# A change to a kernel

A Trainium2 kernel in raw Bass. Each change is traced through the code before it is run; then its result is given, and at the end why.

## The inputs

From the reference program:

~~~python
kernel_name = 'mk_macaron_d2_jaxref_r8_72b3ab'
~~~

The reference program's inputs, by name, type and shape:

~~~text
L0_attn_x: float32 [2, 1024, 256]
L0_attn_Wk: float32 [256, 256]
L0_attn_Wv: float32 [256, 256]
L0_attn_Wo: float32 [256, 256]
L0_attn_ln_gamma: float32 [256]
L0_attn_ln_beta: float32 [256]
L0_ffn_w_gate_router: float32 [8, 256]
L0_ffn_w_gate_proj: float32 [8, 96, 256]
L0_ffn_w_up_proj: float32 [8, 96, 256]
L0_ffn_w_down_proj: float32 [8, 256, 96]
L1_attn_wq_a: float32 [256, 64]
L1_attn_q_a_norm_w: float32 [64]
L1_attn_wq_b: float32 [64, 2048]
L1_attn_wkv_a: float32 [256, 128]
L1_attn_kv_a_norm_w: float32 [64]
L1_attn_wkv_b: float32 [64, 2048]
L1_attn_wo: float32 [1024, 256]
L1_ffn_gate_w: float32 [64, 256]
L1_ffn_w_gate: float32 [64, 176, 256]
L1_ffn_w_up: float32 [64, 176, 256]
L1_ffn_w_down: float32 [64, 256, 176]
L1_ffn_sh_gate: float32 [352, 256]
L1_ffn_sh_up: float32 [352, 256]
L1_ffn_sh_down: float32 [256, 352]
~~~

## The kernel

This version passes the check below. Parts that the changes do not touch are left out, as marked.

~~~python
from contextlib import ExitStack
import concourse.bass as bass
import numpy as np
from concourse import mybir
from concourse.alu_op_type import AluOpType as ALU
F32 = mybir.dt.float32
F32R = mybir.dt.float32r
BF16 = mybir.dt.bfloat16
U32 = mybir.dt.uint32
I32 = mybir.dt.int32
ACT = mybir.ActivationFunctionType
AX = mybir.AxisListType.X
P = 128
BATCH, SEQ, D = 2, 1024, 256
TOKENS = BATCH * SEQ
TILES = TOKENS // P
DK = D // P
GT = 4
GROUPS = TILES // GT
GW = GT * P
# ... lines 21 to 28 left out
E1, F1, K1, FS = 64, 176, 6, 352
CAP = 2 * ((TOKENS * K1 + E1 - 1) // E1)
CT = CAP // P
FA, FB = P, F1 - P
UB = 64
FBM = UB + FB
SLOTS = E1 * CAP
SHARED = [(0, 128), (128, 128), (256, 96)]
NH, NOPE, ROPE, RANK, VD = 16, 64, 64, 64, 64
# ... lines 38 to 40 left out
    def __init__(self, eng, sem, base=0):
        self.eng, self.sem, self.base, self.n = eng, sem, base, 0
# ... lines 43 to 49 left out
def wait_apart(eng, sem, value, core):
    eng.wait_ge(sem, value)
# ... lines 52 to 62 left out
def previous(par, nth):
    return nth if par else nth - 1
def following(par, nth):
    return nth + 1 if par else nth
# ... lines 67 to 75 left out
        sb = lambda name, shape, dt=F32: ctx.enter_context(nc.sbuf_tensor(name, shape, dt))
# ... lines 77 to 92 left out
        def sem(name):
            own.append(self.nc.alloc_semaphore(f"{prefix}_{name}"))
            return own[-1]
        ctx.callback(over)
        return sem
class Norm:
    BANKS = (6, 7)
    def __init__(self, core, ctx, name, sem, src, scale=None, shift=None, keep_xt=True, buffers=1):
        nc = core.nc
        self.core, self.src, self.scale, self.shift, self.keep_xt = core, src, scale, shift, keep_xt
        sb = lambda n, shape, dt=F32: ctx.enter_context(nc.sbuf_tensor(f"{name}_{n}", shape, dt))
# ... lines 104 to 109 left out
        self.xt = sb("xt", [P, DK, TOKENS]) if keep_xt else None
# ... lines 111 to 115 left out
        self.turned = sem("xn_turned")
# ... lines 117 to 137 left out
    def tensor(self, pe, g, banks_free=None, par=0):
# ... lines 139 to 145 left out
        last.then_inc(self.turned, 1)
    def scalar_copies(self, act, g, xg_free=None):
        act.wait_ge(self.turned, g + 1)
        for s, v in xg_free or []:
            act.wait_ge(s, v)
        def copy(dst, k):
            if self.scale is None:
                return act.copy(dst, self.core.bank[self.BANKS[k]][:, :])
            return act.activation(dst, self.core.bank[self.BANKS[k]][:, :], ACT.Identity,
                                  bias=self.shift[:, k:k + 1], scale=self.scale[:, k:k + 1])
# ... lines 156 to 168 left out
        block = ctx.enter_context(nc.Block())
        @block.sync
        def _(sp):
            x = io["x"].rearrange("(t p) d -> p t d", p=P)
            for q in range(4):
                sp.dma_start(core.X[:, 4 * q:4 * q + 4, :], x[:, 4 * q:4 * q + 4, :]).then_inc(loaded, 16)
            sp.dma_start(core.ident[:, :], io["ident"]).then_inc(loaded, 16)
            sp.wait_ge(loaded, 80)
        @block.vector
        def _(dve):
            dve.memset(core.zero[:, :], 0.0)
            dve.memset(core.eps[:, 0:1], LN_EPS)
            dve.memset(core.eps[:, 1:2], RMS_EPS)
# ... lines 182 to 189 left out
        block = ctx.enter_context(nc.Block())
        @block.sync
        def _(sp):
            out = core.io["out"].rearrange("(t p) d -> p t d", p=P)
            for q in range(4):
                sp.dma_start(out[:, 4 * q:4 * q + 4, :], core.X[:, 4 * q:4 * q + 4, :]).then_inc(stored, 16)
            sp.wait_ge(stored, 64)
def small_moe_stage(core, name, clear=False):
    nc, io, X, B = core.nc, core.io, core.X, core.bank
    ROUTE = 10
    with ExitStack() as ctx:
        sb = lambda n, shape, dt=F32: ctx.enter_context(nc.sbuf_tensor(f"{name}_{n}", shape, dt))
        sem = core.semaphores(ctx, f"{name}")
# ... lines 203 to 217 left out
        weight = sb("weight", [P, GT, E0])
        silu = sb("silu", [F0, 2, GW])
        hidden = sb("hidden", [F0, 2, GW])
# ... lines 221 to 227 left out
        hidden_done = sem("hidden_done")
        down_mm = sem("down_mm")
        added = sem("added")
        block = ctx.enter_context(nc.Block())
        @block.sync
        def _(sp):
            for dst, src in ((w_router, "l0_router"), (w_gate, "l0_gate"), (w_up, "l0_up"),
                             (w_down, "l0_down"), (iota, "iota8")):
                sp.dma_start(dst[:], io[src]).then_inc(weights_in, 16)
            if clear:
                clear_slots(core, sp)
        @block.tensor
        def _(pe):
# ... lines 241 to 249 left out
            def gate_up(g, e):
                pe.wait_ge(hidden_done, E0 * g + e + 1)
                for w, b in ((w_gate, B[2 * (e % 2)]), (w_up, B[2 * (e % 2) + 1])):
                    for k in range(DK):
                        last = pe.matmul(b[0:F0, :], w[:, k, e, :], norm.xt[:, k, bass.ds(GW * g, GW)],
                                         start=(k == 0), stop=(k == DK - 1))
                last.then_inc(gate_up_mm, 1)
            def down(g, e):
                pe.wait_ge(hidden_done, E0 * g + e + 3)
                pe.wait_ge(added, E0 * g + e + 1)
                for j in range(GT):
                    last = pe.matmul(B[4 + j // 2][:, (j % 2) * D:(j % 2 + 1) * D],
                                     hidden[:, e % 2, j * P:(j + 1) * P], w_down[:, e, :], start=True, stop=True)
                last.then_inc(down_mm, 1)
# ... lines 264 to 276 left out
        def _(act):
            def group(g, last_group):
# ... lines 279 to 282 left out
                for e in range(E0):
                    act.wait_ge(gate_up_mm, E0 * g + e + 1)
                    act.activation(silu[:, e % 2, :], B[2 * (e % 2)][0:F0, :], ACT.Silu).then_inc(silu_done, 1)
# ... lines 286 to 291 left out
        def _(dve):
# ... lines 293 to 320 left out
            def gated(g, e):
                dve.wait_ge(silu_done, E0 * g + e + 1)
                dve.tensor_tensor(hidden[:, e % 2, :], silu[:, e % 2, :], B[2 * (e % 2) + 1][0:F0, :],
                                  ALU.mult).then_inc(hidden_done, 1)
            def add(g, e):
                dve.wait_ge(down_mm, E0 * g + e + 1)
# ... lines 327 to 340 left out
            dve.sem_inc(hidden_done, 2)
            dve.sem_inc(added, 1)
# ... lines 343 to 354 left out
def ttt_project(core, keys, v_dram):
    nc, io, B = core.nc, core.io, core.bank
    with ExitStack() as ctx:
        sb = lambda n, shape, dt=F32: ctx.enter_context(nc.sbuf_tensor(f"ttt_{n}", shape, dt))
        sem = core.semaphores(ctx, "ttt")
# ... lines 360 to 374 left out
        block = ctx.enter_context(nc.Block())
        @block.sync
        def _(sp):
            for dst, src in ((w_k, "ttt_k"), (w_k_rot, "ttt_k_rot"), (w_v, "ttt_v"), (cos, "cos_a"), (sin, "sin_a")):
                sp.dma_start(dst[:], io[src]).then_inc(weights_in, 16)
            sp.sem_inc(values_out, 16)
            out = v_dram.rearrange("(t p) d -> p t d", p=P)
            with sp.Fori(0, GROUPS) as g:
                sp.wait_ge(values_read, g + 2)
                sp.dma_start(out[:, bass.ds(GT * g, GT), :], values[:, :, :]).then_inc(values_out, 16)
            sp.wait_ge(values_out, 16 * GROUPS + 16)
# ... lines 386 to 409 left out
        def _(act):
# ... lines 411 to 421 left out
            act.sem_inc(values_read, 1)
# ... lines 423 to 426 left out
        def _(dve):
            def group(g, last_group):
                if not last_group:
                    norm.vector(dve, g + 1, [(norm.turned, g + 1)])
                at = bass.ds(GW * g, GW)
# ... lines 432 to 438 left out
                dve.tensor_tensor(keys[:, :, at], keys[:, :, at], turned_part[:, :, :], ALU.add).then_inc(keys_done, 1)
            dve.sem_inc(products, 1)
            dve.sem_inc(keys_done, 1)
# ... lines 442 to 445 left out
def ttt_scan(core, keys, read, v_dram, z_dram):
    nc, io, B = core.nc, core.io, core.bank
    with ExitStack() as ctx:
        sb = lambda n, shape, dt=F32: ctx.enter_context(nc.sbuf_tensor(f"scan_{n}", shape, dt))
        sem = core.semaphores(ctx, "scan")
# ... lines 451 to 457 left out
        turned = sem("turned")
# ... lines 459 to 464 left out
        block = ctx.enter_context(nc.Block())
# ... lines 466 to 469 left out
        def _(sp):
            sp.dma_start(mask[:, :], io["head_mask"]).then_inc(loaded, 16)
            sp.dma_start(state[:, :, :], io["w_start"].rearrange("p (b e) -> p b e", e=DH0)).then_inc(loaded, 16)
            for bg in range(NBG):
                for h in range(HG):
                    sp.dma_start(read[h * MB:(h + 1) * MB, :, bg, :], token_rows(v_dram, bg, h)).then_inc(loaded, 16)
            sp.wait_ge(state_done, STEPS0 + 1)
            for bg in range(NBG):
                for h in range(HG):
                    sp.dma_start(token_rows(z_dram, bg, h), read[h * MB:(h + 1) * MB, :, bg, :]).then_inc(stored, 16)
            sp.wait_ge(stored, 16 * NBG * HG)
        @block.vector
        def _(dve):
            kv = keys[:, :, :].rearrange("p h (b s) -> p (h b) s", b=BATCH)
            def spread_keys(t, par):
                src = kv[:, :, bass.ds(MB * t, MB)].unsqueeze(2).to_broadcast([P, NBG, HG, MB])
                m = mask[:, :].unsqueeze(1).unsqueeze(3).to_broadcast([P, NBG, HG, MB])
                dve.tensor_tensor(k_fm[:, par, :, :, :], src, m, ALU.mult).then_inc(spread, 1)
            def step(t, par, final):
# ... lines 489 to 491 left out
                dve.tensor_tensor(error[:, :, :], z, v, ALU.subtract).then_inc(error_done, 1)
# ... lines 493 to 504 left out
            dve.sem_inc(state_done, 1)
            over_pairs(dve, STEPS0, step)
        @block.tensor
        def _(pe):
            def turn(t, par):
                pe.wait_ge(spread, t + 1)
                for bg in range(NBG):
                    last = pe.transpose(B[2 + par][:, bg * P:(bg + 1) * P],
                                        k_fm[:, par, bg, :, :].rearrange("p h s -> p (h s)"), core.ident[:, :])
                last.then_inc(turned, 1)
            def step(t, par, final):
# ... lines 516 to 532 left out
        def _(act):
            def step(t, par, final):
                act.wait_ge(turned, t + 1)
                act.activation(k_tm[:, par, :, :], B[2 + par][:, :].rearrange("p (b k) -> p b k", k=P),
                               ACT.Copy, scale=-STEP_SCALE).then_inc(k_tm_done, 1)
            over_pairs(act, STEPS0, step)
def ttt_output(core, z_dram):
    nc, io, X, B = core.nc, core.io, core.X, core.bank
    with ExitStack() as ctx:
        sb = lambda n, shape, dt=F32: ctx.enter_context(nc.sbuf_tensor(f"tout_{n}", shape, dt))
        sem = core.semaphores(ctx, "tout")
# ... lines 544 to 551 left out
        block = ctx.enter_context(nc.Block())
        @block.sync
        def _(sp):
            sp.dma_start(z[:, :, :], z_dram.rearrange("(t p) d -> p t d", p=P)).then_inc(loaded, 16)
            for dst, src in ((w_o, "ttt_o"), (gamma, "ttt_gamma"), (beta, "ttt_beta")):
                sp.dma_start(dst[:], io[src]).then_inc(loaded, 16)
# ... lines 558 to 574 left out
        def _(act):
            def group(g, last_group):
                if not last_group:
                    norm.scalar_std(act, g + 1)
                    norm.scalar_copies(act, g + 1, [(out_mm, g + 1)])
            norm.scalar_std(act, 0)
            act.wait_ge(loaded, 64)
            norm.scalar_copies(act, 0)
            over_groups(act, group)
        @block.vector
        def _(dve):
            def group(g, last_group):
                if not last_group:
                    norm.vector(dve, g + 1, [(norm.turned, g + 1)])
                dve.wait_ge(out_mm, g + 1)
                for q in range(2):
                    rows = X[:, bass.ds(GT * g + 2 * q, 2), :]
                    last = dve.tensor_tensor(rows, rows, B[q][:, :].rearrange("p (j d) -> p j d", d=D), ALU.add)
                last.then_inc(added, 1)
            dve.sem_inc(added, 1)
            dve.wait_ge(loaded, 64)
            norm.vector(dve, 0)
            over_groups(dve, group)
def big_moe_stage(core, name):
    nc = core.nc
    with ExitStack() as ctx:
        weight = ctx.enter_context(nc.sbuf_tensor(f"{name}_weight", [P, TILES, K1], F32))
        slot = ctx.enter_context(nc.sbuf_tensor(f"{name}_slot", [P, TILES, K1], U32))
        big_moe_route(core, name, weight, slot)
        big_moe_experts(core, name)
        big_moe_combine(core, name, weight, slot)
def big_moe_route(core, name, weight, slot):
    nc, io, X, B = core.nc, core.io, core.X, core.bank
# ... lines 608 to 610 left out
    NC = len(SHARED)
    with ExitStack() as ctx:
        sb = lambda n, shape, dt=F32: ctx.enter_context(nc.sbuf_tensor(f"{name}_r_{n}", shape, dt))
        sem = core.semaphores(ctx, f"{name}_r")
# ... lines 615 to 633 left out
        before = sb("before", [P, E1])
# ... lines 635 to 640 left out
        silu = sb("silu", [P, 2, GW])
        hidden = sb("hidden", [P, NC, GW])
# ... lines 643 to 649 left out
        begun = sem("begun")
# ... lines 651 to 654 left out
        hidden_done = sem("hidden_done")
        down_mm = sem("down_mm")
        added = sem("added")
        block = ctx.enter_context(nc.Block())
        @block.sync
        def _(sp):
            for dst, src in ((w_router, "l1_router"), (w_gate, "sh_gate"), (w_up, "sh_up"), (iota, "iota64"),
                             (earlier_f, "earlier")):
                sp.dma_start(dst[:], io[src]).then_inc(weights_in, 16)
            for c, (at, n) in enumerate(SHARED):
                sp.dma_start(w_down[0:n, c, :], io["sh_down"][at:at + n, :]).then_inc(weights_in, 16)
        @block.tensor
        def _(pe):
# ... lines 668 to 684 left out
            def gate_up(g, c):
                at, n = SHARED[c]
                pe.wait_ge(hidden_done, NC * g + (2 if c == 2 else 1))
                for w, b in ((w_gate, B[2 * (c % 2)]), (w_up, B[2 * (c % 2) + 1])):
                    for k in range(DK):
                        last = pe.matmul(b[0:n, :], w[:, k, at:at + n], norm.xt[:, k, bass.ds(GW * g, GW)],
                                         start=(k == 0), stop=(k == DK - 1))
                last.then_inc(gate_up_mm, 1)
            def down(g):
                pe.wait_ge(hidden_done, NC * g + NC + 1)
                pe.wait_ge(added, g + 1)
                for j in range(GT):
                    for c, (_, n) in enumerate(SHARED):
                        last = pe.matmul(B[4 + j // 2][:, (j % 2) * D:(j % 2 + 1) * D],
                                         hidden[0:n, c, j * P:(j + 1) * P], w_down[0:n, c, :],
                                         start=(c == 0), stop=(c == NC - 1))
                last.then_inc(down_mm, 1)
            def group(g, par, nth, last_group):
                scores(g)
                gate_up(g, 0)
                gate_up(g, 1)
                places(g)
                gate_up(g, 2)
                if not last_group:
                    norm.tensor(pe, g + 1, [(slots_done, g + 1)], 1 - par)
                down(g)
# ... lines 711 to 715 left out
        def _(act):
            def group(g, par, nth, last_group):
                act.wait_ge(routing, ROUTE * g + 3)
                act.activation(score[:, :, :], score[:, :, :], ACT.Exp).then_inc(exp_done, 1)
                for c, (_, n) in enumerate(SHARED):
# ... lines 721 to 723 left out
                    act.wait_ge(hidden_done, NC * g + (2 if c == 2 else 1))
                    act.activation(silu[0:n, c % 2, :], B[2 * (c % 2)][0:n, :], ACT.Silu).then_inc(silu_done, 1)
# ... lines 726 to 731 left out
        def _(dve):
            def route(g, par):
# ... lines 734 to 737 left out
                s.then(dve.tensor_tensor(score[:, :, :], score[:, :, :], top[:, :, :].to_broadcast([P, GT, E1]),
                                         ALU.subtract))
# ... lines 740 to 742 left out
                s.then(dve.tensor_tensor(score[:, :, :], score[:, :, :], inverse[:, :, :].to_broadcast([P, GT, E1]),
                                         ALU.mult), apart=core)
# ... lines 745 to 752 left out
                s.then(dve.tensor_scalar(total[:, :, :], total[:, :, :], 1e-20, 2.0, ALU.add, ALU.mult))
                s.then(dve.reciprocal(inverse[:, :, :], total[:, :, :]))
                dve.tensor_tensor(share[:, :, :], best[:, :, 0:K1], inverse[:, :, :].to_broadcast([P, GT, K1]),
                                  ALU.mult)
# ... lines 757 to 764 left out
                if not isinstance(g, int) or g > 0:
                    add(g - 1)
                dve.wait_ge(place_mm, g + 1)
                for j in range(GT):
                    at = B[7][:, j * E1:(j + 1) * E1].unsqueeze(1).to_broadcast([P, K1, E1])
                    last = dve.tensor_tensor(hot[:, j, :, :], hot[:, j, :, :], at, ALU.mult)
                s.then(last)
                s.then(dve.tensor_reduce(place[:, :, :], hot[:, :, :, :], AX, ALU.add))
                dve.scalar_tensor_tensor(slot_f[:, :, :], expert[:, :, :], float(CAP), place[:, :, :],
                                         ALU.mult, ALU.add)
                s.then(dve.tensor_scalar(late[:, :, :], place[:, :, :], float(CAP), None, ALU.is_ge))
                s.then(dve.scalar_tensor_tensor(slot_f[:, :, :], late[:, :, :], NOWHERE, slot_f[:, :, :],
                                                ALU.mult, ALU.add))
                s.then(dve.tensor_scalar(late[:, :, :], late[:, :, :], -1.0, 1.0, ALU.mult, ALU.add))
                s.then(dve.tensor_tensor(weight[:, bass.ds(GT * g, GT), :], share[:, :, :], late[:, :, :], ALU.mult))
# ... lines 780 to 787 left out
            def add(g):
                dve.wait_ge(down_mm, g + 2)
                for j in range(GT):
                    last = dve.scalar_tensor_tensor(X[:, GT * g + j, :], B[4 + j // 2][:, (j % 2) * D:(j % 2 + 1) * D],
                                                    0.5, X[:, GT * g + j, :], ALU.mult, ALU.add)
                last.then_inc(added, 1)
            def group(g, par, nth, last_group):
                route(g, par)
                dve.wait_ge(down_mm, g + 1)
                for c, (_, n) in enumerate(SHARED):
                    dve.wait_ge(silu_done, NC * g + c + 1)
                    dve.tensor_tensor(hidden[0:n, c, :], silu[0:n, c % 2, :], B[2 * (c % 2) + 1][0:n, :],
                                      ALU.mult).then_inc(hidden_done, 1)
                    if c == 0 and not last_group:
                        first = isinstance(g, int) and g == 0
                        norm.vector(dve, g + 1, [] if first else
                                    [(norm.turned, g), (scattered[1 - par], 16 * GT * K1 * previous(par, nth))],
                                    1 - par)
            dve.sem_inc(hidden_done, 1)
            dve.sem_inc(added, 1)
            dve.sem_inc(down_mm, 1)
            norm.vector(dve, 0)
            dve.memset(ones[:, :], 1.0)
            dve.memset(before[:, :], 0.0)
            dve.memset(before_b[:, :], 0.0).then_inc(carried, 1)
            dve.wait_ge(weights_in, 128)
            dve.tensor_copy(earlier[:, :], earlier_f[:, :]).then_inc(consts, 1)
            dve.wait_ge(carried, 1)
            dve.sem_inc(consts, 1)
            over_buffered_groups(dve, group)
            add(GROUPS - 1)
            dve.wait_ge(carried, 2 * GROUPS + 1)
        @block.gpsimd
        def _(pool):
            pool.wait_ge(core.cleared, 16 * E1)
            def group(g, par, nth, last_group):
                pool.wait_ge(slots_done, g + 1)
                pool.sem_inc(begun, 1)
                for j in range(GT):
                    for k in range(K1):
                        at = slot_now[par][:, j * K1 + k:j * K1 + k + 1]
                        pool.indirect_dma_start(out=core.slots_x, out_offset=bass.IndirectOffsetOnAxis(ap=at, axis=0),
                                                in_=norm.xn[par][:, j, :], in_offset=None, bounds_check=SLOTS - 1,
                                                oob_is_err=False).then_inc(scattered[par], 16)
            over_buffered_groups(pool, group)
            for par in range(2):
# ... lines 834 to 862 stand in the diff
        stored = [sem(f"stored{i}") for i in range(2)]
        block = ctx.enter_context(nc.Block())
        x_view = core.slots_x.rearrange("(e p j) d -> p e (j d)", p=P, j=CT)
        y_view = core.slots_y.rearrange("(e p j) d -> p e (j d)", p=P, j=CT)
# ... lines 867 to 878 stand in the diff
                sp.dma_start(x[par][:, :, :].rearrange("p j d -> p (j d)"), x_view[:, e, :]).then_inc(x_in[par], 16)
# ... lines 880 to 915 stand in the diff
                sp.wait_ge(stored[par], 16 * (E1 // 2) + 16)
        @block.tensor
# ... lines 918 to 1010 stand in the diff
    nc, X = core.nc, core.X
    with ExitStack() as ctx:
        sb = lambda n, shape, dt=F32: ctx.enter_context(nc.sbuf_tensor(f"{name}_c_{n}", shape, dt))
        sem = core.semaphores(ctx, f"{name}_c")
        at = [sb(f"at{i}", [P, K1], U32) for i in range(2)]
        rows = [sb(f"rows{i}", [P, K1, D]) for i in range(2)]
        begun = sem("begun")
        picked = sem("picked")
        gathered = [sem(f"gathered{i}") for i in range(2)]
        summed = sem("summed")
        block = ctx.enter_context(nc.Block())
        @block.gpsimd
        def _(pool):
            def tile(t, par, left, nth):
                pool.wait_ge(picked, t + 1)
                pool.sem_inc(begun, 1)
                for k in range(K1):
                    pool.indirect_dma_start(out=rows[par][:, k, :], out_offset=None, in_=core.slots_y,
                                            in_offset=bass.IndirectOffsetOnAxis(ap=at[par][:, k:k + 1], axis=0),
                                            bounds_check=SLOTS - 1, oob_is_err=False).then_inc(gathered[par], 16)
            with pool.Fori(0, TILES // 2) as i:
                tile(2 * i, 0, 0, i + 1)
                tile(2 * i + 1, 1, 0, i + 1)
        @block.vector
        def _(dve):
            def pick(t, par):
                dve.tensor_copy(at[par][:, :], slot[:, t, :]).then_inc(picked, 1)
            def tile(t, par, left, nth):
                dve.wait_ge(gathered[par], 16 * K1 * nth)
                for k in range(K1):
                    dve.wait_ge(summed, K1 * t + k + 1)
                    dve.scalar_tensor_tensor(X[:, t, :], rows[par][:, k, :], weight[:, t, k:k + 1], X[:, t, :],
                                             ALU.mult, ALU.add).then_inc(summed, 1)
                if not left:
                    dve.wait_ge(summed, K1 * t + K1 + 1)
                    pick(t + 2, par)
            dve.memset(rows[0][:, :, :], 0.0)
            dve.memset(rows[1][:, :, :], 0.0).then_inc(summed, 1)
            dve.wait_ge(summed, 1)
            pick(0, 0)
            pick(1, 1)
            with dve.Fori(0, TILES // 2 - 1) as i:
                tile(2 * i, 0, 0, i + 1)
                tile(2 * i + 1, 1, 0, i + 1)
            tile(TILES - 2, 0, 2, TILES // 2)
            tile(TILES - 1, 1, 1, TILES // 2)
def mla_stage(core):
    with ExitStack() as ctx:
        sb = lambda n, shape, dt=F32R: ctx.enter_context(core.nc.sbuf_tensor(f"mla_{n}", shape, dt))
# ... lines 1060 to 1069 left out
def mla_project(core, latent, keys_hi, keys_lo, q_latent):
    nc, io, X, B = core.nc, core.io, core.X, core.bank
    W = 2 * RANK + ROPE
    CHAIN = 9
    with ExitStack() as ctx:
        sb = lambda n, shape, dt=F32: ctx.enter_context(nc.sbuf_tensor(f"mlap_{n}", shape, dt))
        sem = core.semaphores(ctx, "mlap")
        norm = Norm(core, ctx, "mlap", sem, X, keep_xt=False)
        w_a = sb("w_a", [P, DK, W])
# ... lines 1079 to 1081 left out
        proj = sb("proj", [P, GT, W])
# ... lines 1083 to 1095 left out
        turned = sem("turned")
        keys_copied = sem("keys_copied")
        copied = sem("copied")
        begun = sem("begun")
        kept_hi = sem("kept_hi")
        kept = sem("kept")
        block = ctx.enter_context(nc.Block())
        @block.sync
        def _(sp):
            for dst, src in ((w_a, "mla_a"), (norm_w, "mla_norms"), (cos, "cos_k"), (sin, "sin_k")):
                sp.dma_start(dst[:], io[src]).then_inc(weights_in, 16)
        @block.tensor
        def _(pe):
            def group(g, last_group):
                pe.wait_ge(norm.xg_done, g + 1)
                pe.wait_ge(chain, CHAIN * g + 1)
                for j in range(GT):
                    for k in range(DK):
                        last = pe.matmul(B[j // 2][:, (j % 2) * D:(j % 2) * D + W],
# ... lines 1115 to 1125 left out
                last.then_inc(turned, 1)
            pe.sem_inc(turned, 1)
# ... lines 1128 to 1131 left out
        def _(act):
            def group(g, last_group):
# ... lines 1134 to 1139 left out
                act.wait_ge(turned, g + 2)
                act.copy(q_latent[:, bass.ds(GW * g, GW)], B[2][:, :])
                act.copy(keys_hi[:, bass.ds(GW * g, GW)], B[3][:, :]).then_inc(keys_copied, 1)
# ... lines 1143 to 1146 left out
        def _(pool):
            pool.sem_inc(kept, 1)
            with pool.Fori(0, GROUPS) as g:
                pool.wait_ge(chain, CHAIN * g + CHAIN + 1)
                pool.sem_inc(begun, 1)
                rows = bass.ds(GT * g, GT)
                pool.tensor_copy(latent[:, rows, 0:RANK], k_n[:, :, 0:RANK]).then_inc(kept_hi, 1)
                pool.wait_ge(kept_hi, g + 1)
                pool.sem_inc(begun, 1)
                pool.tensor_tensor(latent[:, rows, RANK:], k_n[:, :, 0:RANK], latent[:, rows, 0:RANK].bitcast(F32),
                                   ALU.subtract).then_inc(kept, 1)
            pool.wait_ge(kept, GROUPS + 1)
        @block.vector
        def _(dve):
            def group(g, last_group):
                if not last_group:
                    norm.vector(dve, g + 1, [(norm.turned, g + 1)])
                s = Steps(dve, chain, CHAIN * g + 1)
                rows = bass.ds(GT * g, GT)
                dve.wait_ge(proj_mm, g + 1)
                for q in range(2):
                    last = dve.tensor_copy(proj[:, 2 * q:2 * q + 2, :],
                                           B[q][:, :].rearrange("p (j d) -> p j d", d=D)[:, :, 0:W])
                s.then(last)
                s.then(dve.tensor_tensor(square[:, :, :], proj[:, :, 0:2 * RANK], proj[:, :, 0:2 * RANK], ALU.mult))
                s.then(dve.tensor_reduce(mean_sq[:, :, :], square[:, :, :].rearrange("p j (n r) -> p j n r", r=RANK),
                                         AX, ALU.add))
                dve.wait_ge(turned, g + 1)
# ... lines 1175 to 1177 left out
                dve.tensor_tensor(crossed[:, :, 0:half], proj[:, :, pe_at + half:pe_at + ROPE],
                                  sin[:, rows, 0:half], ALU.mult)
                dve.tensor_tensor(crossed[:, :, half:ROPE], proj[:, :, pe_at:pe_at + half],
                                  sin[:, rows, half:ROPE], ALU.mult)
                s.then(dve.tensor_tensor(k_n[:, :, RANK:], proj[:, :, pe_at:], cos[:, rows, :], ALU.mult))
# ... lines 1183 to 1185 left out
                s.then(dve.tensor_tensor(scaled[:, :, :].rearrange("p j (n r) -> p j n r", r=RANK),
                                         proj[:, :, 0:2 * RANK].rearrange("p j (n r) -> p j n r", r=RANK),
                                         inverse[:, :, :].unsqueeze(3).to_broadcast([P, GT, 2, RANK]), ALU.mult))
                wide = lambda w: w.unsqueeze(1).to_broadcast([P, GT, RANK])
                dve.tensor_tensor(k_n[:, :, 0:RANK], scaled[:, :, RANK:], wide(norm_w[:, RANK:]), ALU.mult)
                s.then(dve.tensor_tensor(q_f[:, :, :], scaled[:, :, 0:RANK], wide(norm_w[:, 0:RANK]), ALU.mult))
                s.then(dve.tensor_copy(q_n[:, :, 0:RANK].bitcast(F32R), q_f[:, :, :]))
                s.then(dve.tensor_tensor(q_n[:, :, RANK:].bitcast(F32R), q_f[:, :, :], q_n[:, :, 0:RANK], ALU.subtract))
                assert s.n == CHAIN
                dve.wait_ge(keys_copied, g + 1)
                at = bass.ds(GW * g, GW)
                dve.tensor_tensor(keys_lo[:, at], B[3][:, :], keys_hi[:, at].bitcast(F32), ALU.subtract
                                  ).then_inc(copied, 1)
            dve.sem_inc(chain, 1)
            dve.sem_inc(copied, 1)
# ... lines 1201 to 1203 left out
def mla_absorb(core, q_weight, q_swapped, o_weight):
    nc, io, B = core.nc, core.io, core.bank
    with ExitStack() as ctx:
        sb = lambda n, shape, dt=F32: ctx.enter_context(nc.sbuf_tensor(f"mlab_{n}", shape, dt))
        sem = core.semaphores(ctx, "mlab")
# ... lines 1209 to 1212 left out
        weight = sb("weight", [P, NH, RANK + ROPE])
# ... lines 1214 to 1219 left out
        block = ctx.enter_context(nc.Block())
        @block.sync
        def _(sp):
            for dst, src in ((w_q[:], "mla_q_nope"), (w_k[:], "mla_k"), (w_v[:], "mla_v"), (w_o[:], "mla_o"),
                             (weight[0:RANK, :, RANK:], "mla_q_pe"), (weight[RANK:, :, RANK:], "mla_q_pe"),
                             (swapped[0:RANK], "mla_q_pe_swapped"), (swapped[RANK:], "mla_q_pe_swapped")):
                sp.dma_start(dst, io[src]).then_inc(loaded, 16)
        @block.tensor
        def _(pe):
            pe.wait_ge(loaded, 128)
            for h in range(NH):
                last = pe.matmul(B[h // 8][:, (h % 8) * RANK:(h % 8 + 1) * RANK], w_q[:, h, :], w_k[:, h, :],
                                 start=True, stop=True)
            last.then_inc(q_mm, 1)
            for h in range(NH):
                rows = slice(0, RANK) if h % 2 == 0 else slice(RANK, 2 * RANK)
                last = pe.matmul(B[2 + h // 4][rows, (h // 2 % 2) * D:(h // 2 % 2 + 1) * D], w_v[:, h, :], w_o[:, h, :],
                                 start=True, stop=True)
            last.then_inc(o_mm, 1)
        @block.vector
        def _(dve):
            dve.wait_ge(loaded, 128)
            dve.wait_ge(q_mm, 1)
            for q in range(2):
                last = dve.tensor_copy(weight[:, 8 * q:8 * q + 8, 0:RANK],
# ... lines 1245 to 1247 left out
            dve.tensor_copy(q_weight[0][:], weight[:])
            dve.tensor_copy(q_swapped[0][:], swapped[:]).then_inc(hi_done, 1)
            dve.wait_ge(hi_done, 1)
            dve.tensor_tensor(q_weight[1][:], weight[:], q_weight[0][:].bitcast(F32), ALU.subtract)
            dve.tensor_tensor(q_swapped[1][:], swapped[:], q_swapped[0][:].bitcast(F32), ALU.subtract)
        @block.scalar
        def _(act):
            act.wait_ge(o_mm, 1)
            for q in range(4):
                act.copy(o_weight[:, 2 * q:2 * q + 2, :], B[2 + q][:, :].rearrange("p (h d) -> p h d", d=D))
def mla_attend(core, latent, keys_hi, keys_lo, q_latent, q_weight, q_swapped, o_weight):
    nc, io, X, B = core.nc, core.io, core.X, core.bank
# ... lines 1260 to 1263 left out
    with ExitStack() as ctx:
        sb = lambda n, shape, dt=F32: ctx.enter_context(nc.sbuf_tensor(f"att_{n}", shape, dt))
        sem = core.semaphores(ctx, "att")
# ... lines 1267 to 1287 left out
        zeroed = sem("zeroed")
        begun = sem("begun")
# ... lines 1290 to 1301 left out
        turned = [sem(f"turned{q}") for q in range(2)]
# ... lines 1303 to 1315 left out
        block = ctx.enter_context(nc.Block())
# ... lines 1317 to 1329 left out
        def _(sp):
            sp.dma_start(cos[:, :], io["cos_q"]).then_inc(loaded, 16)
            sp.dma_start(sin[:, :], io["sin_q"]).then_inc(loaded, 16)
        @block.tensor
        def _(pe):
# ... lines 1335 to 1346 left out
            def scores(b, hh, par, j):
# ... lines 1348 to 1350 left out
                at = slice(j * P, (j + 1) * P)
                passes = ((query_hi[par], keys_hi), (query_hi[par], keys_lo), (query_lo[par], keys_hi))
# ... lines 1353 to 1357 left out
            def turn(hh, j):
                u = GT * hh + j
                pe.wait_ge(exp_done, u + 3)
                for q in range(2):
                    pe.wait_ge(lo_done[q], u + 1)
                    for c in range(4):
                        last = pe.transpose(B[4 + q][:, c * P:(c + 1) * P],
                                            probs[j % 2][:, (4 * q + c) * P:(4 * q + c + 1) * P], core.ident[:, :])
                    last.then_inc(turned[q], 1)
# ... lines 1367 to 1429 left out
            pe.sem_inc(query_mm, 2)
            pe.sem_inc(average_mm, 2)
            pe.sem_inc(back_mm, 1)
            over_blocks(pe, block_of_queries)
        @block.scalar
        def _(act):
            def read_cross(hh):
                act.wait_ge(cross_mm, hh + 1)
                act.wait_ge(query_done, hh + 1)
                act.copy(crossed[:, :], B[7][:, :]).then_inc(cross_read, 1)
            def read_query(hh):
                act.wait_ge(query_mm, hh + 3)
                act.copy(raw[:, :], B[7][:, :]).then_inc(query_read, 1)
# ... lines 1443 to 1446 left out
            def read_average(hh):
                act.wait_ge(average_mm, hh + 3)
                act.wait_ge(back_mm, hh + 1)
                act.copy(average[:, :], B[6][:, :]).then_inc(average_read, 1)
            def block_of_queries(n, b, half):
# ... lines 1452 to 1456 left out
                def head(h, hh, par, stage):
                    act.wait_ge(average_mm, hh + 1)
                    for j in range(GT):
                        for q in range(2):
                            act.wait_ge(turned[q], GT * hh + j + 1)
# ... lines 1462 to 1475 left out
                for j in range(GT):
                    act.wait_ge(out_turned, GT * n + j + 1)
                    act.copy(turned_heads[:, 0:4, :], B[4][:, :].rearrange("p (c k) -> p c k", k=P)).then_inc(out_act, 1)
            act.sem_inc(exp_done, 2)
            act.sem_inc(average_read, 1)
            over_blocks(act, block_of_queries)
        @block.gpsimd
        def _(pool):
            def after(sem, value):
                pool.wait_ge(sem, value)
                pool.sem_inc(begun, 1)
# ... lines 1487 to 1492 left out
            def rotate(hh, par, half):
                at = bass.ds(GW * half, GW)
# ... lines 1495 to 1499 left out
                pool.sem_inc(begun, 1)
# ... lines 1501 to 1518 left out
            last.then_inc(zeroed, 1)
            pool.wait_ge(zeroed, 1)
            pool.wait_ge(loaded, 32)
            pool.sem_inc(query_done, 1)
            over_blocks(pool, block_of_queries)
        @block.vector
        def _(dve):
            def maxima(hh, j):
# ... lines 1527 to 1530 left out
                dve.tensor_scalar(bias[:, j % 2:j % 2 + 1], top[:, j % 2:j % 2 + 1], -SM_SCALE, None,
                                  ALU.mult).then_inc(bias_done, 1)
# ... lines 1533 to 1543 left out
            def block_of_queries(n, b, half):
                maxima(NH * n, 0)
                maxima(NH * n, 1)
                def head(h, hh, par, stage):
                    for j in range(GT):
# ... lines 1549 to 1552 left out
                        for q in range(2):
                            rows = (slice(None), slice(4 * q, 4 * q + 4), slice(j * P, (j + 1) * P))
                            dve.wait_ge(hi_done[q], GT * hh + j + 1)
                            dve.tensor_tensor(turned_lo[par][rows], B[4 + q][:, :].rearrange("p (c k) -> p c k", k=P),
                                              turned_hi[par][rows].bitcast(F32), ALU.subtract).then_inc(lo_done[q], 1)
# ... lines 1558 to 1569 left out
            dve.sem_inc(lo_done[0], 1)
            dve.sem_inc(lo_done[1], 1)
            dve.sem_inc(heads_done, 1)
            dve.sem_inc(sum_done, 1)
            dve.sem_inc(added, 1)
# ... lines 1575 to 1579 left out
        core = Core(nc, ctx, io)
# ... lines 1581 to 1584 left out
def rope_tables():
# ... lines 1586 to 1589 left out
    two = lambda a, b: np.concatenate([a, b], axis=1)
# ... lines 1591 to 1609 left out
def laid_out(i):
    rows = lambda w: w.reshape(DK, P, *w.shape[1:]).swapaxes(0, 1)
# ... lines 1612 to 1665 left out
~~~

## The check

Each version is built for the chip and then run in the instruction-level simulator with its race detector on. The run must end, and the outputs must be finite and agree with the reference within bounds. A version can fail by a data race, a semaphore race, a deadlock, NaN or inf, wrong values, a read of memory that it has not written, or a refusal by the build. The simulator fills memory that was never written with NaN and refuses most reads of bytes that still belong to an earlier tile.

## Change 1, to the kernel above

~~~diff
--- before.py
+++ after.py
@@ -834,29 +834,47 @@
                 pool.wait_ge(scattered[par], 16 * GT * K1 * GROUPS // 2)
 def big_moe_experts(core, name):
     nc, io, B = core.nc, core.io, core.bank
+    W = 2 * FA + FBM
     with ExitStack() as ctx:
         sb = lambda n, shape, dt=F32: ctx.enter_context(nc.sbuf_tensor(f"{name}_e_{n}", shape, dt))
+        two = lambda n, shape, dt=F32: [sb(f"{n}{i}", shape, dt) for i in range(2)]
         sem = core.semaphores(ctx, f"{name}_e")
-        x = [sb(f"x{i}", [P, CT, D]) for i in range(2)]
-        w = [sb(f"w{i}", [P, DK, 2 * FA + FBM]) for i in range(2)]
-        down_a = [sb(f"down_a{i}", [P, D]) for i in range(2)]
-        down_b = [sb(f"down_b{i}", [FB, D]) for i in range(2)]
-        xt = sb("xt", [P, 2, DK, CAP])
+        x = two("x", [P, CT, D])
+        w = two("w", [P, DK, W])
+        w_hi = two("w_hi", [P, DK, W], F32R)
+        w_lo = two("w_lo", [P, DK, W], F32R)
+        rows = two("rows", [P, 2, D])
+        rows_hi = two("rows_hi", [P, 2, D], F32R)
+        rows_lo = two("rows_lo", [P, 2, D], F32R)
+        xt_hi = two("xt_hi", [P, DK, CAP], F32R)
+        xt_lo = two("xt_lo", [P, DK, CAP], F32R)
         silu_a = sb("silu_a", [P, CAP])
         silu_b = sb("silu_b", [FB, CAP])
-        hidden_a = [sb(f"hidden_a{i}", [P, CAP]) for i in range(2)]
-        hidden_b = [sb(f"hidden_b{i}", [FB, CAP]) for i in range(2)]
-        y = [sb(f"y{i}", [P, CT, D]) for i in range(2)]
+        hidden_a = two("hidden_a", [P, CAP])
+        hidden_b = two("hidden_b", [FB, CAP])
+        hidden_a_hi = two("hidden_a_hi", [P, CAP], F32R)
+        hidden_b_hi = two("hidden_b_hi", [FB, CAP], F32R)
+        hidden_a_lo = two("hidden_a_lo", [P, CAP], F32R)
+        hidden_b_lo = two("hidden_b_lo", [FB, CAP], F32R)
+        y = two("y", [P, CT, D])
+        zeroed = sem("zeroed")
         x_in = [sem(f"x_in{i}") for i in range(2)]
         w_in = [sem(f"w_in{i}") for i in range(2)]
-        down_in = [sem(f"down_in{i}") for i in range(2)]
+        rows_in = [sem(f"rows_in{i}") for i in range(2)]
+        w_hi_done = sem("w_hi_done")
+        w_lo_done = sem("w_lo_done")
+        rows_hi_done = sem("rows_hi_done")
+        rows_lo_done = sem("rows_lo_done")
+        begun = sem("begun")
         turned = sem("turned")
-        xt_act = sem("xt_act")
-        xt_dve = sem("xt_dve")
+        xt_hi_done = sem("xt_hi_done")
+        xt_lo_done = sem("xt_lo_done")
         a_mm = sem("a_mm")
         b_mm = sem("b_mm")
         silu_done = sem("silu_done")
         hidden_done = sem("hidden_done")
+        hidden_hi_done = sem("hidden_hi_done")
+        hidden_lo_done = sem("hidden_lo_done")
         down_mm = sem("down_mm")
         y_act = sem("y_act")
         y_dve = sem("y_dve")
@@ -867,12 +885,14 @@
         gate_up_view = io["l1_gate_up"].rearrange("e p k f -> p e (k f)")
         down_view = io["l1_down"].rearrange("e f d -> f e d")
         def over_steps(eng, step):
+            step(0, 0, 1, None)
             with eng.Fori(0, E1 // 2 - 2) as i:
                 step(2 * i + 1, 1, i + 1, None)
                 step(2 * i + 2, 0, i + 2, None)
             step(E1 - 3, 1, E1 // 2 - 1, 2)
             step(E1 - 2, 0, E1 // 2, 1)
             step(E1 - 1, 1, E1 // 2, 0)
+        first = lambda e: isinstance(e, int) and e == 0
         @block.sync
         def _(sp):
             def load_x(e, par):
@@ -880,36 +900,35 @@
             def load_w(e, par):
                 sp.dma_start(w[par][:, :, :].rearrange("p k f -> p (k f)"), gate_up_view[:, e, :]
                              ).then_inc(w_in[par], 16)
-            def load_down(e, par):
-                sp.dma_start(down_a[par][:, :], down_view[0:FA, e, :]).then_inc(down_in[par], 16)
-                sp.dma_start(down_b[par][:, :], down_view[FA:F1, e, :]).then_inc(down_in[par], 16)
+            def load_rows(e, par):
+                sp.dma_start(rows[par][:, 0, :], down_view[0:FA, e, :]).then_inc(rows_in[par], 16)
+                sp.dma_start(rows[par][0:FB, 1, :], down_view[FA:F1, e, :]).then_inc(rows_in[par], 16)
             def store_y(e, par):
                 sp.wait_ge(y_act, e + 2)
                 sp.wait_ge(y_dve, e + 2)
                 sp.dma_start(y_view[:, e, :], y[par][:, :, :].rearrange("p a b -> p (a b)")).then_inc(stored[par], 16)
             def step(e, par, nth, last):
-                if last is None or last >= 2:
-                    sp.wait_ge(b_mm, e + 1)
-                    load_w(e + 2, par)
                 if last is None:
                     sp.wait_ge(turned, e + 2)
                     load_x(e + 3, 1 - par)
-                if last != 0:
-                    sp.wait_ge(down_mm, e)
-                    load_down(e + 1, 1 - par)
-                store_y(e - 1, 1 - par)
+                    sp.wait_ge(w_lo_done, e + 2)
+                    load_w(e + 3, 1 - par)
+                if last is None or last == 2:
+                    sp.wait_ge(rows_lo_done, e + 1)
+                    load_rows(e + 2, par)
+                if not first(e):
+                    store_y(e - 1, 1 - par)
             for par in range(2):
                 sp.sem_inc(stored[par], 16)
                 load_x(par, par)
                 load_w(par, par)
-            load_down(0, 0)
+            sp.wait_ge(zeroed, 1)
+            for par in range(2):
+                load_rows(par, par)
             sp.wait_ge(turned, 1)
             load_x(2, 0)
-            load_down(1, 1)
-            sp.wait_ge(b_mm, 1)
+            sp.wait_ge(w_lo_done, 1)
             load_w(2, 0)
-            sp.wait_ge(turned, 2)
-            load_x(3, 1)
             over_steps(sp, step)
             store_y(E1 - 1, 1)
             for par in range(2):
@@ -918,93 +937,136 @@
         def _(pe):
             def turn(e, par, nth):
                 pe.wait_ge(x_in[par], 16 * nth)
+                if not first(e):
+                    pe.wait_ge(xt_lo_done, e)
                 for k in range(DK):
                     for j in range(CT):
                         last = pe.transpose(B[6 + k][:, j * P:(j + 1) * P], x[par][:, j, k * P:(k + 1) * P],
                                             core.ident[:, :])
                 last.then_inc(turned, 1)
             def gate_up(e, par, nth):
-                pe.wait_ge(w_in[par], 16 * nth)
-                pe.wait_ge(xt_act, e + 1)
-                pe.wait_ge(xt_dve, e + 1)
-                pe.wait_ge(hidden_done, e + 1)
-                for at, m, b, done in ((0, FA, B[0], None), (FA, FA, B[1], a_mm), (2 * FA, FBM, B[2], b_mm)):
+                pe.wait_ge(w_lo_done, e + 1)
+                pe.wait_ge(xt_lo_done, e + 1)
+                passes = ((w_hi, xt_hi), (w_hi, xt_lo), (w_lo, xt_hi))
+                for at, m, b, done in ((0, FA, 0, None), (FA, FA, 1, a_mm), (2 * FA, FBM, 2, b_mm)):
+                    if b != 1:
+                        pe.wait_ge(hidden_done, 2 * e + (2 if b else 1))
                     for k in range(DK):
-                        last = pe.matmul(b[0:m, 0:CAP], w[par][:, k, at:at + m], xt[:, par, k, :],
-                                         start=(k == 0), stop=(k == DK - 1))
+                        for i, (weight, token) in enumerate(passes):
+                            last = pe.matmul(B[b][0:m, 0:CAP], weight[par][:, k, at:at + m], token[par][:, k, :],
+                                             start=(k == 0 and i == 0), stop=(k == DK - 1 and i == 2))
                     if done is not None:
                         last.then_inc(done, 1)
             def down(e, par, nth):
-                pe.wait_ge(down_in[par], 32 * nth)
-                pe.wait_ge(hidden_done, e + 2)
+                pe.wait_ge(rows_lo_done, e + 1)
+                pe.wait_ge(hidden_lo_done, e + 1)
                 pe.wait_ge(y_act, e + 1)
                 pe.wait_ge(y_dve, e + 1)
                 for j in range(CT):
                     out = B[3 + j // 2][:, (j % 2) * D:(j % 2 + 1) * D]
-                    pe.matmul(out, hidden_a[par][:, j * P:(j + 1) * P], down_a[par][:, :], start=True, stop=False)
-                    last = pe.matmul(out, hidden_b[par][:, j * P:(j + 1) * P], down_b[par][:, :],
-                                     start=False, stop=True)
+                    at = slice(j * P, (j + 1) * P)
+                    for c, (hi, lo, n) in enumerate(((hidden_a_hi, hidden_a_lo, FA), (hidden_b_hi, hidden_b_lo, FB))):
+                        for i, (h, weight) in enumerate(((hi, rows_hi), (hi, rows_lo), (lo, rows_hi))):
+                            last = pe.matmul(out, h[par][:, at], weight[par][0:n, c, :],
+                                             start=(c == 0 and i == 0), stop=(c == 1 and i == 2))
                 last.then_inc(down_mm, 1)
             def step(e, par, nth, last):
-                gate_up(e, par, nth)
                 if last != 0:
                     turn(e + 1, 1 - par, following(par, nth))
-                down(e - 1, 1 - par, previous(par, nth))
+                gate_up(e, par, nth)
+                if not first(e):
+                    down(e - 1, 1 - par, previous(par, nth))
             turn(0, 0, 1)
-            gate_up(0, 0, 1)
-            turn(1, 1, 1)
             over_steps(pe, step)
             down(E1 - 1, 1, E1 // 2)
         @block.scalar
         def _(act):
-            def silu(e):
+            def split(e, par, nth):
+                act.wait_ge(turned, e + 1)
+                for k in range(DK):
+                    act.copy(xt_hi[par][:, k, :], B[6 + k][:, 0:CAP]).then_inc(xt_hi_done, 1)
+                act.wait_ge(w_in[par], 16 * nth)
+                act.copy(w_hi[par][:, :, :], w[par][:, :, :]).then_inc(w_hi_done, 1)
+            def silu(e, par):
                 act.wait_ge(a_mm, e + 1)
                 act.activation(silu_a[:, :], B[0][:, 0:CAP], ACT.Silu).then_inc(silu_done, 1)
                 act.wait_ge(b_mm, e + 1)
                 act.activation(silu_b[:, :], B[2][0:FB, 0:CAP], ACT.Silu).then_inc(silu_done, 1)
-            def turn(e, par):
-                act.wait_ge(turned, e + 1)
-                act.copy(xt[:, par, 0, :], B[6][:, 0:CAP]).then_inc(xt_act, 1)
+                act.wait_ge(hidden_done, 2 * e + 3)
+                act.copy(hidden_a_hi[par][:, :], hidden_a[par][:, :]).then_inc(hidden_hi_done, 1)
+                act.wait_ge(hidden_done, 2 * e + 4)
+                act.copy(hidden_b_hi[par][:, :], hidden_b[par][:, :]).then_inc(hidden_hi_done, 1)
             def output(e, par, nth):
                 act.wait_ge(stored[par], 16 * nth)
                 act.wait_ge(down_mm, e + 1)
                 act.copy(y[par][:, 0:2, :], B[3][:, :].rearrange("p (j d) -> p j d", d=D)).then_inc(y_act, 1)
             def step(e, par, nth, last):
-                silu(e)
                 if last != 0:
-                    turn(e + 1, 1 - par)
-                output(e - 1, 1 - par, previous(par, nth))
+                    split(e + 1, 1 - par, following(par, nth))
+                silu(e, par)
+                if not first(e):
+                    output(e - 1, 1 - par, previous(par, nth))
             act.sem_inc(y_act, 1)
-            turn(0, 0)
-            silu(0)
-            turn(1, 1)
+            split(0, 0, 1)
             over_steps(act, step)
             output(E1 - 1, 1, E1 // 2)
+        @block.gpsimd
+        def _(pool):
+            def after(sem, value):
+                pool.wait_ge(sem, value)
+                pool.sem_inc(begun, 1)
+            def split_w(e, par):
+                after(w_hi_done, e + 1)
+                pool.tensor_tensor(w_lo[par][:, :, :], w[par][:, :, :], w_hi[par][:, :, :].bitcast(F32),
+                                   ALU.subtract).then_inc(w_lo_done, 1)
+            def split_rows(e, par, nth):
+                after(rows_in[par], 32 * nth)
+                pool.tensor_copy(rows_hi[par][:, :, :], rows[par][:, :, :]).then_inc(rows_hi_done, 1)
+                after(rows_hi_done, e + 1)
+                pool.tensor_tensor(rows_lo[par][:, :, :], rows[par][:, :, :], rows_hi[par][:, :, :].bitcast(F32),
+                                   ALU.subtract).then_inc(rows_lo_done, 1)
+            def step(e, par, nth, last):
+                if last != 0:
+                    split_w(e + 1, 1 - par)
+                split_rows(e, par, nth)
+            pool.memset(rows[0][:, 1, :], 0.0)
+            pool.memset(rows[1][:, 1, :], 0.0).then_inc(zeroed, 1)
+            pool.wait_ge(zeroed, 1)
+            split_w(0, 0)
+            over_steps(pool, step)
         @block.vector
         def _(dve):
+            def split(e, par):
+                for k in range(DK):
+                    dve.wait_ge(xt_hi_done, 2 * e + k + 1)
+                    last = dve.tensor_tensor(xt_lo[par][:, k, :], B[6 + k][:, 0:CAP],
+                                             xt_hi[par][:, k, :].bitcast(F32), ALU.subtract)
+                last.then_inc(xt_lo_done, 1)
             def hidden(e, par):
                 dve.wait_ge(silu_done, 2 * e + 1)
-                dve.tensor_tensor(hidden_a[par][:, :], silu_a[:, :], B[1][:, 0:CAP], ALU.mult)
+                dve.tensor_tensor(hidden_a[par][:, :], silu_a[:, :], B[1][:, 0:CAP], ALU.mult).then_inc(hidden_done, 1)
                 dve.wait_ge(silu_done, 2 * e + 2)
                 dve.tensor_tensor(hidden_b[par][:, :], silu_b[:, :], B[2][UB:UB + FB, 0:CAP], ALU.mult
                                   ).then_inc(hidden_done, 1)
-            def turn(e, par):
-                dve.wait_ge(turned, e + 1)
-                dve.tensor_copy(xt[:, par, 1, :], B[7][:, 0:CAP]).then_inc(xt_dve, 1)
+                dve.wait_ge(hidden_hi_done, 2 * e + 1)
+                dve.tensor_tensor(hidden_a_lo[par][:, :], hidden_a[par][:, :], hidden_a_hi[par][:, :].bitcast(F32),
+                                  ALU.subtract)
+                dve.wait_ge(hidden_hi_done, 2 * e + 2)
+                dve.tensor_tensor(hidden_b_lo[par][:, :], hidden_b[par][:, :], hidden_b_hi[par][:, :].bitcast(F32),
+                                  ALU.subtract).then_inc(hidden_lo_done, 1)
             def output(e, par, nth):
                 dve.wait_ge(stored[par], 16 * nth)
                 dve.wait_ge(down_mm, e + 1)
                 dve.tensor_copy(y[par][:, 2, :], B[4][:, 0:D]).then_inc(y_dve, 1)
             def step(e, par, nth, last):
+                if last != 0:
+                    split(e + 1, 1 - par)
                 hidden(e, par)
-                if last != 0:
-                    turn(e + 1, 1 - par)
-                output(e - 1, 1 - par, previous(par, nth))
+                if not first(e):
+                    output(e - 1, 1 - par, previous(par, nth))
             dve.sem_inc(y_dve, 1)
-            dve.sem_inc(hidden_done, 1)
-            turn(0, 0)
-            hidden(0, 0)
-            turn(1, 1)
+            dve.sem_inc(hidden_done, 2)
+            split(0, 0)
             over_steps(dve, step)
             output(E1 - 1, 1, E1 // 2)
 def big_moe_combine(core, name, weight, slot):
~~~

### Trace

1. Hunks in order.
 - Allocation: fp32 `xt`, `down_a` and `down_b` give way to pairs `w_hi/w_lo`, `rows/rows_hi/rows_lo`, `xt_hi/xt_lo` and `hidden_*_hi/lo`. New semaphores include `zeroed`, `rows_in`, `w_hi_done`, `w_lo_done`, `rows_hi_done`, `rows_lo_done`, `begun`, `xt_hi_done`, `xt_lo_done`, `hidden_hi_done` and `hidden_lo_done`.
 - `over_steps`: starts with `step(0, 0, 1, None)`; `first(e)` is added.
 - sync: loads of x, w and rows move to new waits.
 - tensor: `turn` comes before `gate_up` in a step; matmuls run three F32R passes into B0..B2 and B3/B4.
 - scalar: copies B6/B7, w and hidden into hi parts.
 - gpsimd: new stream; it forms `w_lo`, `rows_hi` and `rows_lo`.
 - vector: `xt_lo`, the hidden products and their low parts.

2. Sizes. CAP = 2*192 = 384, CT = 3, FB = 48, FBM = 112, W = 368. Per partition: x 6144; w family 3*5888 = 17664; rows family 3*4096 = 12288; xt 12288; silu 3072; hidden family 6*3072 = 18432; y 6144. The sum is 76032 bytes, plus X at 16384 and small residents, far under about 208 KiB. Bank columns are 384 fp32 (1536 bytes) and 2*256 fp32 (2048 bytes), so each output fits one bank.

3. Operands and first writers. gpsimd touches only `w*` and `rows*`, all SBUF. Both matmul operands in every pass are F32R. `rows[i][:, 1, :]` is memset over all partitions, then `sp.wait_ge(zeroed, 1)` precedes the DMA into `rows[par][0:FB, 1, :]`; `rows[par][:, 0, :]` is filled by 128 rows. So `pool.tensor_copy(rows_hi[par][:, :, :], ...)` reads written bytes. Partitions 48 to 127 of half 1 stay zero from the memset.

4. Trip numbers. e=0: nth 1; e=1: 1; e=2: 2; e=61: `E1 // 2 - 1` = 31; e=62 and 63: 32. All equal e//2+1. `following(1, 1)` = 2 for e=2, and `previous(1, 1)` = 1 for e=0. Loads of x: 0,1,2 in the prologue, then e+3 for e=0..60, ending at 63. Loads of w are the same. Rows: 0,1, then e+2 for e=0..61, ending at 63. Counts agree.

5. Is the transpose path safe in B6/B7? ACT copies B6, increments `xt_hi_done`, then copies B7. DVE reads B6 after `2 * e + 1` and B7 after `2 * e + 2`, so the two never share a bank. PE rewrites them after `pe.wait_ge(xt_lo_done, e)`, which for e=1 needs 1, the DVE split of 0. The closing line is that wait.

6. Does ACT overwrite `xt_hi[1-par]` for e+1 while `gate_up(e-1)` still reads it? `split(e+1)` waits `turned` e+2. On PE, `turn(e+1)` in step e follows step e-1's `gate_up(e-1)`, and the Trainium skill's TensorE page states that MATMULs start and complete in program order. This also covers `w_hi`, and `w_lo` by way of `w_hi_done`. The raw `w` is reloaded after `sp.wait_ge(w_lo_done, e + 2)`, the last reader of its old contents.

7. B0..B2. The seed of `hidden_done` is 2. For e=1, B0 needs 3 (first product of expert 0) and B2 needs 4 (second). The first product also read B1 and came after the silu read of B0. ACT reads B2[0:48] and DVE reads B2[64:112] only after `silu_done` 2e+2. Ordered.

8. Hidden. ACT waits 2e+3 and 2e+4, that is 3 and 4 at e=0; DVE waits `hidden_hi_done` 1 and 2. Rewriting `hidden_a_hi[par]` at e needs `down(e-2)`: ACT came through `a_mm` e+1, and `gate_up(e)` is issued after `down(e-2)`. `silu_a` is reused only after ACT's own waits on both products. These close.

9. Outputs. `y_act` and `y_dve` start at 1; `down(e)` waits e+1, the output of e-1. `stored` starts at 16; output 2 waits 32, the store of 0. Final value is 16*33, matching `16 * (E1 // 2) + 16`.

10. Can the streams block one another? Trip 0: gpsimd memsets, `zeroed`; ACT `split(0)` needs `turned` 1 and `w_in[0]` 16, both free; `split_w(0)` gives `w_lo_done` 1; SP loads w 2; PE `turn(1)` needs `xt_lo_done` 1. In step 0 SP needs `turned` 2, `w_lo_done` 2 and `rows_lo_done` 1, none of which depends on its later loads. At a middle e, `split(e+1)` needs load e+1, issued in SP step e-2 behind `w_lo_done` e. No cycle.

11. Who keeps gpsimd from overwriting `rows_hi[par]` and `rows_lo[par]` while PE `down(e-2)` reads them? `split_rows(e, par, nth)` waits only on `rows_in[par]` and its own `rows_hi_done`. `load_rows(e, par)` was issued behind `sp.wait_ge(rows_lo_done, ...)`, a gpsimd event; PE is not named.

12. Indirect order at a middle trip, e=10. Before `split_rows(10)` the stream runs `split_w(11)`, waiting `w_hi_done` 12. ACT gives that after `turned` 12, from `turn(11)` in PE step 10. PE step 9 ended with `down(8)`, which is therefore complete. So the guard is `split_w`'s wait, one step ahead. For e=62: `split_w(63)` needs `turned` 64, from `turn(63)` in PE step 62, after step 61's `down(60)`. Closed as well.

13. The last trip, e=63, `last` = 0: `if last != 0: split_w(...)` is skipped and `split_rows(63, 1, 32)` runs directly. The earlier user of `rows_hi[1]` is `down(61)`. In PE step 62 the order is `turn(63)`, `gate_up(62)`, `down(61)`. The newest PE event gpsimd knows is `turn(63)`, which precedes `down(61)`.

14. Could another path carry it? `rows_in[1]` at 1024 comes from `load_rows(63, 1)` in SP step 61, after `rows_lo_done` 62. The most recent store SP made before it is `store_y(59)` in step 60; `store_y(60)` follows the load. Neither includes `down(61)`. ACT's `w_hi_done` 64 is in its step 62 before `silu(62)`, with `output(60)` as its last output. `rows_hi_done` is gpsimd's own. No edge reaches from `down(61)` to the write of `rows_hi[1]`, nor to that of `rows_lo[1]`.

15. Weighing: arithmetic, capacity, first reads and progress hold. One write-after-read is unordered: `pool.tensor_copy(rows_hi[1])` for expert 63 against `down(61)`'s matmul reads, and likewise `rows_lo[1]`. `down(61)` also waits for `hidden_lo_done` 62 and sits behind three-pass `gate_up(62)`, so it can well be late. The missing order exists on every schedule; wrong values would follow only on some. The forecast is that the race detector reports a data race at the tail of the expert loop.

Verdict before the run: it fails with a data race (chance of passing: 6 in 100).

### Result

The version failed with a data race.

~~~text
RaceCondition: Single-core race (core 0)
WRITE(moe_a_e_rows_hi1) without proper synchronization with prior op READ(moe_a_e_rows_hi1) which is PE instruction #4415, but this WRITE is only synchronized with PE instructions through #4382.
Prior Instruction I-3924 :  PE Matmult out=[dt.float32@bank4_set:[[512, 128], [1, 256]]] in=[dt.float32r@moe_a_e_rows_hi1_set:[[512, 128], [1, 256]], dt.float32r@moe_a_e_hidden_a_lo1_set+256:[[384, 128], [1, 128]]] start_tensor_calc=False stop_tensor_calc=False tile_size=(128, 128) tile_position=(0, 0) 
Current Instruction I-4208 :  PL TensorCopy out=[dt.float32r@moe_a_e_rows_hi1_set:[[512, 128], [1, 512]]] in=[dt.float32@moe_a_e_rows1_set:[[512, 128], [1, 512]]]  update:S[moe_a_e_rows_hi_done]++1
~~~

## Trying a fix

Steps 11 to 14 found this. PE #4382 is the last transpose of `turn(63)`; 18 matmuls of `gate_up(62)` and the 15th of `down(61)` (`j=2, c=0`, `lo` with `rows_hi`) make #4415. I-4208 is expert 63's `pool.tensor_copy`, which needs `down_mm` at 62.

~~~diff
--- before.py
+++ after.py
@@ -1029,4 +1029,6 @@
                 if last != 0:
                     split_w(e + 1, 1 - par)
+                else:
+                    after(down_mm, e - 1)
                 split_rows(e, par, nth)
             pool.memset(rows[0][:, 1, :], 0.0)
~~~

`down(61)` raises `down_mm` to 62 after its last read of `rows_hi[1]` and `rows_lo[1]`, so the new wait orders both writes. Earlier trips keep the order through `split_w`. `down(61)` needs only `rows_lo_done` 62, given in the previous gpsimd step, so no cycle arises. The increment of `down(62)` follows the counted ones on PE and does not race. What remains is a second fault hidden in the unsimulated tail, or a numeric bound; both seem unlikely. Chance of passing: 91 in 100.

The patched version passed the check.

The run confirms that ordering expert 63's `split_rows` after `down(61)` is enough for the check; the patched version was not run on a chip. The patch cures the fault: one wait orders both Pool writes, and every line of the change is kept. It gives up the overlap of that last split with `gate_up(62)` and `down(61)`. The try's remark on cycles needs a correction: `rows_lo_done` 62 comes from `split_rows(61)`, two gpsimd steps before expert 63's. `down(61)` also waits for `hidden_lo_done`, `y_act` and `y_dve`, and it stands behind `gate_up(62)`, which needs `w_lo_done` 63 from `split_w(62)`. None of these depends on expert 63's split, so there is still no cycle. A wait inside `split_rows` from expert 2 on would also do, but repeats order that `split_w` already gives.

## Why change 1 failed

The rule comes from the code, with the skill's overview: engines are ordered only through semaphores, so a Pool write needs a chain of waits back to the buffer's last PE reader. Before the change there was no Pool stream here and no split copy: PE read `down_a` and `down_b` directly, and SP reloaded them behind `sp.wait_ge(down_mm, e)`. A chip could feed expert 63's weights to `down(61)`; whether timing allows it is not run.

The trace in hindsight. The cause was reached. Steps 11 to 14 decided it, and they hold: step 11 found that PE is not named in the waits of `split_rows`, step 12 found the guard in `split_w`, step 13 found it missing on the last trip, and step 14 closed the other paths. Recounted, `rows_in[1]` is 32*32 = 1024, `load_rows(63, 1)` falls in SP step 61, and `store_y(60)` follows it. The byte sum 76032, the trip numbers and the `stored` total 528 = 16*33 also hold. One clause of step 1 is false: the loads of x do not move to new waits, since `load_x(e + 3, 1 - par)` still stands behind `sp.wait_ge(turned, e + 2)`; nothing rested on it. The message shows the write of `rows_hi[1]`; the second write named, `rows_lo[1]`, follows it on Pool and the patched version orders it by the same wait. Its pass agrees with what steps 2 to 10 conclude. The residents that step 2 adds, X and the small ones, rested on left-out lines.

To carry over. When a buffer's reuse is guarded only through another task of the same engine's step, check the peeled last trips where that task is skipped, and find which event then orders the write after the buffer's last reader.
